# A change to a kernel

A Trainium2 kernel in raw Bass. Each change is traced through the code before it is run; then its result is given, and at the end why.

## The inputs

From the reference program:

~~~python
kernel_name = 'mk_recurrent_d1_jaxref_r8_d03f1b'
_drawn_inputs = setup_inputs
def setup_inputs(seed: int=0):
    np.random.seed(seed)
    _w = jnp.asarray
    def _L0_attn_setup():
        import jax, jax.numpy as jnp
        import numpy as np
        B, SQ, H = (2, 256, 256)
        NH = 16
        HN = H // NH
        key = jax.random.key(seed)
        ks = jax.random.split(key, 6)
        query = jax.random.normal(ks[0], (B, SQ, H), dtype=jnp.float32)
        k_in = jax.random.normal(ks[1], (B, SQ, H), dtype=jnp.float32)
        v_in = jax.random.normal(ks[2], (B, SQ, H), dtype=jnp.float32)
        Wqkv = jax.random.normal(ks[3], (3 * H, H), dtype=jnp.float32) * (1.0 / np.sqrt(H))
        Wproj = jax.random.normal(ks[4], (H, H), dtype=jnp.float32) * (1.0 / np.sqrt(H))
        bproj = jnp.zeros((H,), dtype=jnp.float32)
        return {'query': query, 'key': k_in, 'value': v_in, 'Wqkv': Wqkv, 'Wproj': Wproj, 'bproj': bproj}
    _L0_attn_in = _L0_attn_setup()
    def _L0_ffn_setup():
        import jax, jax.numpy as jnp
        import numpy as np
        L, N, E, H, K = (256, 8, 256, 1024, 8)
        key = jax.random.key(seed)
        ks = jax.random.split(key, 6)
        return {'x': jax.random.normal(ks[0], (L, N, E), dtype=jnp.float32), 'proj1': jax.random.normal(ks[1], (H, E), dtype=jnp.float32) * 0.02, 'proj1_bias': jax.random.normal(ks[2], (H,), dtype=jnp.float32) * 0.02, 'proj2': jax.random.normal(ks[3], (E, H), dtype=jnp.float32) * 0.02, 'proj2_bias': jax.random.normal(ks[4], (E,), dtype=jnp.float32) * 0.02, 'gate_w': jax.random.normal(ks[5], (E, K), dtype=jnp.float32)}
    _L0_ffn_in = _L0_ffn_setup()
    _d = {'L0_attn_query': _L0_attn_in['query'], 'L0_attn_key': _L0_attn_in['key'], 'L0_attn_value': _L0_attn_in['value'], 'L0_attn_Wqkv': _L0_attn_in['Wqkv'], 'L0_attn_Wproj': _L0_attn_in['Wproj'], 'L0_attn_bproj': _L0_attn_in['bproj'], 'L0_ffn_proj1': _L0_ffn_in['proj1'], 'L0_ffn_proj1_bias': _L0_ffn_in['proj1_bias'], 'L0_ffn_proj2': _L0_ffn_in['proj2'], 'L0_ffn_proj2_bias': _L0_ffn_in['proj2_bias'], 'L0_ffn_gate_w': _L0_ffn_in['gate_w']}
    _x0 = _d['L0_attn_query']
    _d['L0_attn_query'] = jax.random.normal(jax.random.fold_in(jax.random.key(seed), 1), (4, 256, 256), dtype=_x0.dtype)
    del _x0
    return _d
def setup_inputs(seed=0):
    import zlib
    import numpy as np
    out = dict(_drawn_inputs(seed))
    spreads = {'L0_attn_bproj': (0.0, 2.0)}
    factors = {'L0_attn_Wqkv': 6.253,
     'L0_attn_Wproj': 6.218,
     'L0_ffn_proj1': 5.661,
     'L0_ffn_proj1_bias': 8.0,
     'L0_ffn_proj2': 4.859,
     'L0_ffn_proj2_bias': 8.0}
    for name, (base, spread) in spreads.items():
        noise = np.random.default_rng([zlib.crc32(name.encode()), seed]).standard_normal(out[name].shape)
        drawn = base * np.exp(spread * noise) if base else spread * noise
        out[name] = jnp.asarray(drawn.astype(out[name].dtype))
    for name, factor in factors.items():
        out[name] = (out[name] * factor).astype(out[name].dtype)
    return out
~~~

## The kernel

This version passes the check below. Parts that the changes do not touch are left out, as marked.

~~~python
import concourse.bass as bass
from concourse import mybir
from contextlib import ExitStack
B, SQ, E = 4, 256, 256
NH, HN = 16, 16
F = 1024
P = 128
TOK = B * SQ
TT = TOK // P
HALF = TOK // 2
KC = E // P
FC = F // P
EPS = 1e-5
SCALE = HN ** -0.5
HP = NH // 2
GROUPS = B * 4
STK = 48
STM = STK + 2
WARM = 5
EARLY = TT // 2
ON_POOL = (2, 3, 4, 5, 6)
BY_ACT = (4, 6)
VW = HN + 1
TOGETHER = [(0, 1, 2), (3, 4, 5), (6, 7, 8), (9,), (10, 11)]
SPOTS = {("F2", 4): (6, 0), ("F2", 5): (7, 0), ("F2", 6): (6, 0), ("F2", 7): (7, 0),
# ... lines 26 to 30 left out
BESIDE = {("PV", 1): ("PV", 0), ("PV", 4): ("PV", 3), ("PV", 7): ("PV", 6), ("PV", 11): ("PV", 10),
          ("PJ", 1): ("PJ", 0), ("PJ", 3): ("PJ", 2)}
LAST = GROUPS - B
CHUNKS = (0, 2, 1, 3)
PAIRS = ([(j, b) for half in range(2) for j in range(2) for b in (2 * half, 2 * half + 1)]
         + [(j, b) for j in range(2, 4) for b in range(B)])
def build_order():
# ... lines 38 to 43 left out
    ffn = [("F2", u, part) for u in range(TT) for part in range(4)]
    filler = [("F1", n) for n in range(FC)] + [("V", 1, p) for p in range(2)]
    filler += ffn[:4 * TT // 2] + [("F1", n) for n in range(FC, 2 * FC)]
    units = [("S", w) for w in range(2 * GROUPS)]
    for ahead in (4, 2, 3, 3, 4, 4, 4, 3, 2, 3, 2):
        order += [filler.pop(0) for _ in range(ahead)] + [units.pop(0) for _ in range(min(3, len(units)))]
    assert not filler and not units
    for j in range(HP // 2):
        order.insert(order.index(("S", 2 * PAIRS.index((j, B - 1)) + 1)) + 1, ("MT", j))
    def st(n):
        return [("ST", w) for w in range(3 * n, min(3 * n + 3, 2 * GROUPS))]
    def f2(u, *parts):
        return [("F2", u, part) for part in parts]
    def pv(*groups):
        return [("PV", g) for g in groups]
    def pj(*tiles):
        return [("PJ", u, kc) for u in tiles for kc in range(KC)]
    def fin(*tiles):
        return [("FIN", u) for u in tiles]
# ... lines 63 to 68 left out
def layer_kernel(nc, x, wqkv, w1, b1, w2, b2, wp, bp, out):
    f32, f32r = mybir.dt.float32, mybir.dt.float32r
    ALU, ACT, AX = mybir.AluOpType, mybir.ActivationFunctionType, mybir.AxisListType
    order = build_order()
    def steps(*kinds):
        return [s for s in order if s[0] in kinds]
    ctx = ExitStack()
    with ctx:
        def sem(name):
            return ctx.enter_context(nc.semaphore(name))
        slab = 53184
        arena = ctx.enter_context(nc.sbuf_tensor("arena", [P, slab], f32))
        base = nc.sbuf_base - slab * 4
        used = [0]
        def at(name, shape, dtype, where=None):
            size = 4
            for n in shape[1:]:
                size *= n
            if where is None:
                where = used[0]
                used[0] += (size + 31) // 32 * 32
                assert used[0] <= slab * 4, (name, used[0])
            return nc.alloc_sbuf_tensor_at(name, shape, dtype, offset=base + where)
        KB = 1024
        hT_at = used[0]
        hTh = at("hTh", [P, FC, HALF], f32r)
        hTl_at = used[0]
        hTl = at("hTl", [P, FC, HALF], f32r)
        hG = at("hG", [P, FC, HALF], f32, hTl_at)
        xs = at("xs", [P, TT, E], f32, hT_at)
        stage_at = used[0]
        stage = at("stage", [P, 2, 4, 2, HALF], f32r)
        PT = at("PT", [P, 4, 2, 2, SQ], f32, stage_at)
        ctxn = at("ctxn", [P, KC, SQ], f32, stage_at + 16 * KB)
# ... lines 103 to 105 left out
        cTh = at("cTh", [P, 2, KC, SQ], f32r, stage_at + 24 * KB)
        cTl = at("cTl", [P, 2, KC, SQ], f32r, stage_at + 28 * KB)
        qs = at("qs", [P, HP, TOK], f32r)
        ks = at("ks", [P, HP, TOK], f32r)
        xTh_at = used[0]
        xTh = at("xTh", [P, KC, TOK], f32r)
        xTl_at = used[0]
        xTl = at("xTl", [P, KC, TOK], f32r)
        xb = at("xb", [P, TT, E], f32, xTh_at)
        fin = at("fin", [P, 4, E], f32, xTl_at)
        bg = at("bg", [P, 2, E], f32, xTl_at + 4 * KB)
        ctxT_last = at("ctxT_last", [P, KC, SQ], f32, xTl_at + 6 * KB)
        w1h_at = used[0]
        w1h = at("w1h", [P, KC, F], f32r)
        PT_more = at("PT_more", [P, 2, 2, 2, SQ], f32, w1h_at)
        w1l_at = used[0]
        w1l = at("w1l", [P, KC, F], f32r)
        w1_raw = at("w1_raw", [P, KC, F], f32, w1l_at)
        PT_last = at("PT_last", [P, 2, 2, 2, SQ], f32, w1l_at)
        w2_at = used[0]
        w2s = at("w2s", [P, FC, 2, E], f32r)
        w2_in_place = at("w2_in_place", [P, FC, 2, E], f32, w2_at)
        wps = at("wps", [P, KC, E], f32)
        wq_at = used[0]
        wqh = at("wqh", [P, 3, KC, E], f32r)
        wql_at = used[0]
        wql = at("wql", [P, 3, KC, E], f32r)
        wqkv_raw = at("wqkv_raw", [P, 3, KC, E], f32, hTl_at)
        gate = at("gate", [P, TT, E], f32, wq_at)
        yh = at("yh", [P, 2, E], f32, wq_at + 8 * KB)
        th = at("th", [P, 2, E], f32, wq_at + 10 * KB)
        VA = at("VA", [P, TT, NH, VW], f32)
        ident = at("ident", [P, P], f32)
        ones = at("ones", [2, SQ], f32)
        warm = at("warm", [P, HALF // 2], f32, stage_at + 28 * KB)
        cd = at("cd", [P, 3, SQ], f32)
        b1s = at("b1s", [P, FC], f32)
        b2s = at("b2s", [P, E], f32)
        bps = at("bps", [P, E], f32)
        stats = at("stats", [P, TT, 6], f32)
        mv = at("mv", [P, TT, 2], f32)
        veps = at("veps", [P, TT], f32)
        mhalf = at("mhalf", [P, TT], f32)
        rstd = at("rstd", [P, TT], f32)
        negm = at("negm", [P, HP // 2, 2, 2, B, 2], f32)
        mt = at("mt", [P, HP // 2, 32], f32)
        mm = at("mm", [P, HP // 2, 2, 32], f32r)
        rc = at("rc", [P, 3, SQ // 32], f32)
        bank = ctx.enter_context(nc.psum_tensor("bank", [P, 8, HALF], f32))
        x_in = [sem(f"x_in{b}") for b in range(B)]
        wqkv_in = [sem(f"wqkv_in{c}") for c in range(3)]
        w1_in, w2_in, wp_in, bias_in = (sem(n) for n in ("w1_in", "w2_in", "wp_in", "bias_in"))
        x_again = sem("x_again")
        stored = [sem(f"stored{u}") for u in range(TT)]
        ident_set, ident_ready, ones_ready, va_ones, mhalf_set = (
            sem(n) for n in ("ident_set", "ident_ready", "ones_ready", "va_ones", "mhalf_set"))
        wqk_hi, wqk_lo, wv_hi, wv_lo, w1_hi, w1_lo, w2_hi, w2_lo = (
            sem(n) for n in ("wqk_hi", "wqk_lo", "wv_hi", "wv_lo", "w1_hi", "w1_lo", "w2_hi", "w2_lo"))
        stats_done, mv_done, veps_done, rstd_done, xn_done = (
            sem(n) for n in ("stats_done", "mv_done", "veps_done", "rstd_done", "xn_done"))
        xt_made, xt_hi, xt_lo = sem("xt_made"), sem("xt_hi"), sem("xt_lo")
        qk_made, qk_hi, qk_lo = sem("qk_made"), sem("qk_hi"), sem("qk_lo")
        v_made, v_out, f1_made, gelu_done = sem("v_made"), sem("v_out"), sem("f1_made"), sem("gelu_done")
        h_hi, h_lo, warm_set = sem("h_hi"), sem("h_lo"), sem("warm_set")
        stacked = [[sem(f"stacked{h}{q}") for q in range(2)] for h in range(2)]
        ones_rows = sem("ones_rows")
        s_made, max_done, st_made, exp_done = sem("s_made"), sem("max_done"), sem("st_made"), sem("exp_done")
        mt_done, m_hi, m_lo = sem("mt_done"), sem("m_hi"), sem("m_lo")
        m_rows = [sem(f"m_rows{j}") for j in range(HP // 2)]
        pv_made, cd_out, rc_done, norm_done, norm_pool = (
            sem(n) for n in ("pv_made", "cd_out", "rc_done", "norm_done", "norm_pool"))
        turned, ct_hi, ct_lo, wp_hi, wp_lo = (sem(n) for n in ("turned", "ct_hi", "ct_lo", "wp_hi", "wp_lo"))
        f2_made, f2_out, b2_half, yh_side, yh_done, yh_part, yh_pool, th_done, gate_done, gate_part, gate_pool, bg_done, xb_done = (
            sem(n) for n in ("f2_made", "f2_out", "b2_half", "yh_side", "yh_done", "yh_part", "yh_pool", "th_done",
                              "gate_done", "gate_part",
                              "gate_pool", "bg_done", "xb_done"))
        pj_made, gated, fin_done, fin_pool = sem("pj_made"), sem("gated"), sem("fin_done"), sem("fin_pool")
        first_f1 = order.index(("F1", 0))
        def banks():
            home, free, taken, turn, count = {}, {}, {}, 0, {}
            for n, s in enumerate(order):
                kind = s[0]
                if kind in ("MT", "GATE", "TURN", "FIN", "KEEP"):
                    continue
                if kind == "QA":
                    home[s] = (4 + s[1],)
                    continue
                if kind == "F2" and s[1] < EARLY and s[2] > 0:
                    continue
                late = s[:2] in SPOTS
                if kind == "XT":
                    home[s] = (2 * (s[1] % 2), 2 * (s[1] % 2) + 1)
                elif kind == "S":
                    home[s] = (2 * (s[1] % 3), 2 * (s[1] % 3) + 1)
                elif kind == "ST":
                    home[s] = (2 * ((s[1] + 2) % 3), 2 * ((s[1] + 2) % 3) + 1)
                elif late:
                    home[s] = (SPOTS[s[:2]][0],)
                else:
                    home[s] = (4 + turn % 4,) if n < first_f1 else (6 + turn % 2,)
                    turn += 1
                beside = BESIDE.get(s[:2])
                free[s] = list(dict.fromkeys(w for k in home[s] for who, w in taken.get(k, ()) if who != beside))
                whole = not late or kind == "PV" or s[2] == (KC - 1 if kind == "PJ" else 3)
                if whole:
                    count[kind] = count.get(kind, 0) + 1
                done = {"XT": xt_lo, "QK": qk_lo, "V": v_out, "F1": gelu_done, "F2": yh_done if late else f2_out,
                        "S": max_done, "ST": exp_done, "PV": cd_out, "PJ": gated}[kind]
                for k in home[s]:
                    taken[k] = [e for e in taken.get(k, ()) if e[0] == beside]
                    if whole:
                        value = count[kind] * (KC if kind == "XT" else 1) - (EARLY if kind == "F2" and late else 0)
                        taken[k].append((s[:2], (done, value)))
            return home, free
        home, free = banks()
        def bank_of(*s):
            return bank[:, home[s][0], :]
        def spot(kind, n):
            k, half = SPOTS[kind, n]
            return bank[:, k, half * E:(half + 1) * E]
        def exp_of(w):
            place = w % 8
            return PT[:, place] if place < 4 else PT_more[:, place - 4] if place < 6 else PT_last[:, place - 6]
        def sums_of(u):
            return gate[:, EARLY + 2 * (u % 2):EARLY + 2 * (u % 2) + 2]
        def scores_of(*s):
            return bank[:, home[s][0]:home[s][0] + 2, :].rearrange("p a (q c) -> p a q c", q=2)
        def ctx_of(j):
            return ctxT_last if j == HP // 2 - 1 else ctxT
        def quarter(w, c, q):
            return w[:, c].rearrange("p k (q g r) -> p k q g r", q=2, r=4)[:, :, q]
        def as_loaded(c, q):
            return wqkv_raw[:, c].rearrange("p k (g q r) -> p k g q r", q=2, r=4)[:, :, :, q]
        out_t = out.rearrange("(b p t) e -> p b t e", p=P, t=2)
        def store(engine, queue, u):
            if u in ON_POOL:
                engine.wait_ge(fin_pool, ON_POOL.index(u) + 1)
            else:
                engine.wait_ge(fin_done, u + 1 - len([n for n in ON_POOL if n < u]))
            queue.dma_start(out_t[:, u // 2, u % 2, :], fin[:, u % 4, :]).then_inc(stored[u], 16)
        def halves_of(g):
            kc, odd = divmod(g % B, 2)
            return ctxn[:, kc, :].rearrange("p (c r) -> p c r", r=32)[:, :, HN * odd:HN * (odd + 1)]
        def by_rows(n):
            return cd[:, n, :].rearrange("p (c r) -> p c r", r=32)
        block = ctx.enter_context(nc.Block())
        @block.sync
        def _(sp):
# ... lines 254 to 270 left out
            for q in range(2):
                for h in range(2):
                    cols = slice(h * HALF, (h + 1) * HALF)
                    for i, stack, parts in ((q, qs, (0, 0, 1)), (2 + q, ks, (0, 1, 0))):
                        sp.wait_ge(qk_hi, 4 * h + CHUNKS.index(i) + 1)
# ... lines 276 to 283 left out
            for par in range(2):
                sp.dma_start(ks[64 * par + STK:64 * par + STM, :, :].bitcast(f32)
                             .rearrange("p h (b t) -> p (h b) t", t=SQ),
                             ones[0:2, None, :].to_broadcast([2, HP * B, SQ])).then_inc(ones_rows, 16)
            for j in range(HP // 2):
                if j == 2:
                    sp.wait_ge(f1_made, 2 * FC)
                    sp.dma_start(xb[:].rearrange("p (b t) e -> p b (t e)", t=2), x_t).then_inc(x_again, 16)
                sp.wait_ge(m_hi, j + 1)
                sp.wait_ge(m_lo, j + 1)
                for m in range(4):
                    for part in range(2):
                        rows = qs[STK + part:P:64, 2 * j:2 * j + 2, :].rearrange("a h (g t) -> a (h g) t", t=P)
                        sp.dma_start(rows[:, :, 32 * m:32 * m + 32].bitcast(f32),
                                     mm[32 * m:32 * m + 32, j, part, :].bitcast(f32)).then_inc(m_rows[j], 16)
            for u in range(TT):
# ... lines 300 to 304 left out
        def _(pool):
# ... lines 306 to 312 left out
            def rsqrt(b):
                pool.wait_ge(veps_done, b + 1)
                nc.gpsimd.tensor_tensor(rstd[:, 2 * b:2 * b + 2], veps[:, 2 * b:2 * b + 2],
                                        mhalf[:, 2 * b:2 * b + 2], ALU.pow).then_inc(rstd_done, 1)
# ... lines 317 to 331 left out
            for kc in range(KC):
                pool.wait_ge(w1_hi, kc + 1)
                nc.gpsimd.tensor_tensor(w1l[:, kc, :], w1_raw[:, kc, :], w1h[:, kc, :].bitcast(f32),
                                        ALU.subtract).then_inc(w1_lo, 1)
            def early_gate(u):
# ... lines 337 to 348 left out
            def split_maxima(j):
                pool.wait_ge(mt_done, j + 1)
                nc.gpsimd.tensor_copy(mm[:, j, 0, :], mt[:, j, :]).then_inc(m_hi, 1)
                pool.wait_ge(m_hi, j + 1)
                nc.gpsimd.tensor_tensor(mm[:, j, 1, :], mt[:, j, :], mm[:, j, 0, :].bitcast(f32),
                                        ALU.subtract).then_inc(m_lo, 1)
            for n in range(2 * FC):
                if n in (3, 4):
                    pool.wait_ge(w2_hi, n - 2)
                    fs = slice(4 * (n - 3), 4 * (n - 3) + 4)
                    nc.gpsimd.tensor_tensor(w2s[:, fs, 1, :], w2_in_place[:, fs, 1, :], w2s[:, fs, 0, :].bitcast(f32),
                                            ALU.subtract).then_inc(w2_lo, 1)
# ... lines 361 to 376 left out
            def add_bias(u):
                if u < EARLY:
                    pool.wait_ge(gate_pool, u + 1)
                else:
                    pool.wait_ge(gate_done, u - EARLY + 1)
                if u >= 2:
                    pool.wait_ge(xb_done, u - 1)
                nc.gpsimd.tensor_tensor(bg[:, u % 2, :], gate[:, u, :], bps[:], ALU.mult).then_inc(bg_done, 1)
                pool.wait_ge(bg_done, u + 1)
                nc.gpsimd.tensor_tensor(xb[:, u, :], xb[:, u, :], bg[:, u % 2, :], ALU.add).then_inc(xb_done, 1)
            n_gate = 0
            for s in order[order.index(("ST", 0)):]:
                if s[0] == "TURN":
# ... lines 390 to 393 left out
                    nc.gpsimd.tensor_copy(cTh[:, j % 2, kc, :], ctxT[:, kc, :]).then_inc(ct_hi, 1)
                if s[0] == "PV" and s[1] >= LAST:
                    n = s[1] - LAST
                    slot = n % 3
                    pool.wait_ge(rc_done, len(TOGETHER) + n + 1)
                    pool.wait_ge(turned, LAST // 2 - KC + n // 2 + 1)
                    nc.gpsimd.tensor_tensor(halves_of(s[1]), by_rows(slot)[:, :, 0:HN],
                                            rc[:, slot, :, None].to_broadcast([P, SQ // 32, HN]),
                                            ALU.mult).then_inc(norm_pool, 1)
                if s[0] == "FIN" and s[1] in ON_POOL:
                    u = s[1]
                    pool.wait_ge(gated, u + 1)
                    pool.wait_ge(xb_done, u + 1)
                    nc.gpsimd.tensor_tensor(fin[:, u % 4, :], fin[:, u % 4, :], xb[:, u, :], ALU.add).then_inc(fin_pool, 1)
                last = 4 if s == ("ST", 0) else s[1] if s[0] == "F2" and s[2] == 3 else TT if s[0] == "GATE" else 0
                while n_gate < last:
                    add_bias(n_gate)
                    n_gate += 1
        @block.scalar
        def _(act):
            act.wait_ge(warm_set, 1)
            nc.scalar.activation(rc[0:1, 0, 0:1], warm[0:1, 0:1], ACT.Gelu)
            def high_wqk(c):
                act.wait_ge(wqkv_in[c], 16)
                for q in range(2):
                    nc.scalar.activation(quarter(wqh, c, q), as_loaded(c, q), ACT.Copy).then_inc(wqk_hi, 1)
            high_wqk(0)
            n_qk = n_v = n_f1 = late = 0
            for s in order:
                if s[0] == "XT":
                    b = s[1]
                    act.wait_ge(xt_made, b + 1)
                    for kc in range(KC):
                        nc.scalar.activation(xTh[:, kc, b * SQ:(b + 1) * SQ], bank[:, home[("XT", b)][kc], 0:SQ],
                                             ACT.Copy).then_inc(xt_hi, 1)
                    if b == 0:
                        high_wqk(1)
                        act.wait_ge(wqkv_in[2], 16)
                        nc.scalar.activation(wqh[:, 2], wqkv_raw[:, 2], ACT.Copy).then_inc(wv_hi, 1)
                elif s[0] == "QK":
                    h, i = s[1:]
                    act.wait_ge(qk_made, n_qk + 1)
                    nc.scalar.activation(stage[:, h, i, 0, :], bank_of(*s), ACT.Copy,
                                         scale=SCALE if i < 2 else 1.0).then_inc(qk_hi, 1)
                    n_qk += 1
                    if n_qk in (2, 4):
                        act.wait_ge(w1_in, 16)
                        kc = n_qk // 2 - 1
                        nc.scalar.activation(w1h[:, kc, :], w1_raw[:, kc, :], ACT.Copy).then_inc(w1_hi, 1)
                elif s[0] == "V":
                    h, p = s[1:]
                    act.wait_ge(v_made, n_v + 1)
                    tt = 4 * h + 2 * p
                    nc.scalar.activation(VA[:, tt:tt + 2, :, 0:HN],
                                         bank_of(*s).rearrange("p (t n d) -> p t n d", t=2, d=HN),
                                         ACT.Copy).then_inc(v_out, 1)
                    n_v += 1
                elif s[0] == "F1":
                    f = s[1] % FC
                    if n_f1 == 0:
                        act.wait_ge(bias_in, 48)
                        act.wait_ge(xt_made, B)
                    if n_f1 in (3, 4):
                        act.wait_ge(w2_in, 16)
                        fs = slice(4 * (n_f1 - 3), 4 * (n_f1 - 3) + 4)
                        nc.scalar.activation(w2s[:, fs, 0, :], w2_in_place[:, fs, 1, :], ACT.Copy).then_inc(w2_hi, 1)
                    if n_f1 == FC:
                        act.wait_ge(f2_made, TT // 2)
                    if n_f1 == FC + 6:
                        act.wait_ge(wp_in, 128)
                        act.wait_ge(stacked[1][0], 192)
                        act.wait_ge(stacked[1][1], 192)
                        nc.scalar.activation(wph[:], wps[:], ACT.Copy).then_inc(wp_hi, 1)
                    act.wait_ge(f1_made, n_f1 + 1)
                    nc.scalar.activation(hG[:, f, :], bank_of(*s), ACT.Gelu,
                                         bias=b1s[:, f:f + 1]).then_inc(gelu_done, 1)
                    n_f1 += 1
                    act.wait_ge(gelu_done, n_f1)
                    nc.scalar.activation(hTh[:, f, :], hG[:, f, :], ACT.Copy).then_inc(h_hi, 1)
                elif s[0] == "ST":
                    w = s[1]
                    act.wait_ge(st_made, w + 1)
                    if w < 4:
                        act.wait_ge(stacked[0][0], 192)
                        act.wait_ge(stacked[0][1], 192)
                    if 4 <= w < 8:
                        act.wait_ge(f1_made, 2 * FC)
                    if w >= 8:
                        act.wait_ge(pv_made, (w - 8) // 2 + 1)
                    nc.scalar.activation(exp_of(w), scores_of(*s), ACT.Exp).then_inc(exp_done, 1)
                    if late and w % 3 == 2:
                        act.wait_ge(yh_done, late - EARLY + 1)
                        if late >= EARLY + 2:
                            act.wait_ge(gate_done, late - EARLY - 1)
                        else:
                            act.wait_ge(gate_pool, late - 1)
                        nc.scalar.activation(th[:, late % 2, :], yh[:, late % 2, :], ACT.Tanh).then_inc(th_done, 1)
                        late = 0
                elif s[0] == "F2" and s[2] == 3 and s[1] < EARLY:
                    u = s[1]
                    if u == 0:
                        act.wait_ge(v_made, 4)
                    act.wait_ge(f2_made, u + 1)
                    if u >= 2:
                        act.wait_ge(gate_pool, u - 1)
                    nc.scalar.activation(sums_of(u).rearrange("p a e -> p (a e)"), bank_of("F2", u, 0), ACT.Copy,
                                         scale=0.5).then_inc(f2_out, 1)
                    act.wait_ge(yh_pool, u + 1)
                    nc.scalar.activation(th[:, u % 2, :], sums_of(u)[:, 0], ACT.Tanh).then_inc(th_done, 1)
                elif s[0] == "F2" and s[2] == 3:
                    late = s[1]
            for u in BY_ACT:
                store(act, act, u)
        @block.vector
        def _(dve):
            def norm_stats(b):
                dve.wait_ge(x_in[b], 16)
                for t in (2 * b, 2 * b + 1):
                    nc.vector.bn_stats(stats[:, t, :], xs[:, t, :]).then_inc(stats_done, 1)
            def norm_eps(b):
                for t in (2 * b, 2 * b + 1):
                    dve.wait_ge(stats_done, t + 1)
                    nc.vector.bn_aggr(mv[:, t, :], stats[:, t, :]).then_inc(mv_done, 1)
                dve.wait_ge(mv_done, 2 * b + 2)
                nc.vector.tensor_scalar_add(veps[:, 2 * b:2 * b + 2], mv[:, 2 * b:2 * b + 2, 1],
                                            EPS).then_inc(veps_done, 1)
            def norm_apply(b):
                dve.wait_ge(rstd_done, b + 1)
                for t in (2 * b, 2 * b + 1):
                    nc.vector.tensor_scalar(xs[:, t, :], xs[:, t, :], mv[:, t, 0:1], rstd[:, t:t + 1],
                                            ALU.subtract, ALU.mult).then_inc(xn_done, 1)
            def turn_back(g):
                j, kc = g // B, g % B // 2
                if g < LAST:
                    dve.wait_ge(norm_done, g + 1)
                else:
                    dve.wait_ge(norm_pool, g - LAST + 1)
                if 1 <= j < HP // 2 - 1:
                    dve.wait_ge(ct_lo, KC * (j - 1) + kc + 1)
                nc.vector.transpose(ctx_of(j)[:, kc, :], ctxn[:, kc, :]).then_inc(turned, 1)
            def finish_gate(u):
                dve.wait_ge(gate_pool, EARLY)
                dve.wait_ge(yh_done, u - EARLY + 1)
                dve.wait_ge(th_done, u + 1)
                nc.vector.scalar_tensor_tensor(gate[:, u, :], th[:, u % 2, :], 1.0, yh[:, u % 2, :],
                                               ALU.add, ALU.mult).then_inc(gate_done, 1)
# ... lines 540 to 550 left out
            for s in order:
                if s[0] == "XT":
                    b = s[1]
                    cols = slice(b * SQ, (b + 1) * SQ)
                    for kc in range(KC):
                        dve.wait_ge(xt_hi, KC * b + kc + 1)
                        nc.vector.tensor_tensor(xTl[:, kc, cols], bank[:, home[("XT", b)][kc], 0:SQ],
                                                xTh[:, kc, cols].bitcast(f32), ALU.subtract).then_inc(xt_lo, 1)
                    if b == 0:
                        norm_apply(1)
# ... lines 561 to 563 left out
                    if b == 1:
                        norm_apply(2)
                        norm_eps(3)
                elif s[0] == "QK":
                    h, i = s[1:]
                    dve.wait_ge(qk_hi, n_qk + 1)
                    nc.vector.scalar_tensor_tensor(stage[:, h, i, 1, :], bank_of(*s),
                                                   SCALE if i < 2 else 1.0, stage[:, h, i, 0, :].bitcast(f32),
                                                   ALU.mult, ALU.subtract).then_inc(qk_lo, 1)
                    n_qk += 1
                    if n_qk == 1:
                        norm_apply(3)
                elif s == ("F1", 4):
                    dve.wait_ge(bias_in, 48)
                    nc.vector.tensor_scalar(b2s[:], b2s[:], 0.5, None, ALU.mult).then_inc(b2_half, 1)
                elif s[0] == "S":
                    j, b = PAIRS[s[1] // 2]
                    dve.wait_ge(s_made, s[1] + 1)
                    nc.vector.tensor_reduce(negm[:, j, :, s[1] % 2, b, :], scores_of(*s),
                                            axis=AX.X, op=ALU.max, negate=True).then_inc(max_done, 1)
                elif s[0] == "MT":
                    j = s[1]
                    dve.wait_ge(max_done, 2 * (PAIRS.index((j, B - 1)) + 1))
                    nc.vector.transpose(mt[:, j, :], negm[:, j].rearrange("p a h b q -> p (a h b q)")).then_inc(mt_done, 1)
                elif s[0] == "PV" and s[1] >= LAST:
                    n = s[1] - LAST
                    slot = n % 3
# ... lines 591 to 597 left out
                    if n == 2:
                        turn_back(s[1] - 1)
                elif s[0] == "PV" and s[1] in (t[-1] for t in TOGETHER):
                    turn, groups = next((n, t) for n, t in enumerate(TOGETHER) if t[-1] == s[1])
                    if groups[0] == 0:
                        dve.wait_ge(stacked[1][0], 192)
                        dve.wait_ge(stacked[1][1], 192)
                    else:
                        dve.wait_ge(norm_done, groups[0])
                    for n, g in enumerate(groups):
                        dve.wait_ge(pv_made, g + 2 if BESIDE.get(("PV", g + 1)) == ("PV", g) else g + 1)
                        nc.vector.transpose(cd[:, n, :], spot("PV", g)).then_inc(cd_out, 1)
                    tv = cd[:].rearrange("p n (c r) -> p n c r", r=32)
                    dve.wait_ge(cd_out, groups[-1] + 1)
                    nc.vector.reciprocal(rc[:, 0:len(groups)], tv[:, 0:len(groups), :, HN]).then_inc(rc_done, 1)
                    dve.wait_ge(rc_done, turn + 1)
                    for n, g in enumerate(groups):
                        j, b = divmod(g, B)
# ... lines 616 to 621 left out
                        if odd:
                            turn_back(g)
                elif s[0] == "F2" and s[2] == 3 and s[1] >= EARLY:
                    u = s[1]
                    if u == EARLY:
                        dve.wait_ge(b2_half, 1)
                    dve.wait_ge(f2_made, u + 1)
                    if u >= EARLY + 2:
                        dve.wait_ge(gate_done, u - EARLY - 1)
                    else:
                        dve.wait_ge(gate_pool, u - 1)
                    nc.vector.scalar_tensor_tensor(yh[:, u % 2, :], bank_of("F2", u, 0)[:, E:2 * E], 0.5, b2s[:],
                                                   ALU.mult, ALU.add).then_inc(yh_side, 1)
                    dve.wait_ge(yh_side, u - EARLY + 1)
                    nc.vector.scalar_tensor_tensor(yh[:, u % 2, :], bank_of("F2", u, 0)[:, 0:E], 0.5, yh[:, u % 2, :],
                                                   ALU.mult, ALU.add).then_inc(yh_done, 1)
                    if u > EARLY:
                        finish_gate(u - 1)
                elif s[0] == "GATE":
                    finish_gate(TT - 1)
                elif s[0] == "TURN":
                    kc, j = s[1:]
                    dve.wait_ge(ct_hi, KC * j + kc + 1)
                    nc.vector.tensor_tensor(cTl[:, j % 2, kc, :], ctxT[:, kc, :],
                                            cTh[:, j % 2, kc, :].bitcast(f32), ALU.subtract).then_inc(ct_lo, 1)
                elif s[0] == "PJ" and s[2] == KC - 1:
                    u = s[1]
                    dve.wait_ge(pj_made, u + 2 if BESIDE.get(("PJ", u + 1)) == ("PJ", u) else u + 1)
                    if u < EARLY:
                        dve.wait_ge(gate_pool, u + 1)
                    else:
                        dve.wait_ge(gate_done, u - EARLY + 1)
                    if 4 <= u < TT - 1:
                        dve.wait_ge(stored[u - 4], 16)
                    nc.vector.tensor_tensor(fin[:, u % 4, :] if u < TT - 1 else spot("PJ", u), spot("PJ", u),
                                            gate[:, u, :], ALU.mult).then_inc(gated, 1)
                    if u == 4:
                        turn_back(GROUPS - 1)
                elif s[0] == "FIN" and s[1] not in ON_POOL:
                    u = s[1]
                    dve.wait_ge(gated, u + 1)
                    dve.wait_ge(xb_done, u + 1)
                    if u == TT - 1:
                        dve.wait_ge(stored[u - 4], 16)
                    nc.vector.tensor_tensor(fin[:, u % 4, :], fin[:, u % 4, :] if u < TT - 1 else spot("PJ", u),
                                            xb[:, u, :], ALU.add).then_inc(fin_done, 1)
        @block.tensor
        def _(pe):
            def product(dst, lhs, rhs, chunks, first=True, last=True, rhs_hi=None, lhs_lo=None, rhs_lo=None,
                        passes=((0, 0), (1, 0), (0, 1))):
                todo = [(kc, a, b) for a, b in passes for kc in chunks]
                for n, (kc, a, b) in enumerate(todo):
                    if rhs_hi and (a, b) == (0, 0):
                        pe.wait_ge(rhs_hi[0], rhs_hi[1] + kc + 1)
                    if rhs_lo and (a, b) == (0, 1):
                        pe.wait_ge(rhs_lo[0], rhs_lo[1] + kc + 1)
                    if lhs_lo and (a, b, kc) == (1, 0, chunks[0]):
                        pe.wait_ge(*lhs_lo)
                    m = nc.tensor.matmul(dst, lhs(kc, a), rhs(kc, b), start=first and n == 0,
                                         stop=last and n == len(todo) - 1)
                return m
            def wait_free(s):
                for done, value in free[s]:
                    pe.wait_ge(done, value)
            def warm_up():
                for _ in range(WARM):
                    nc.tensor.matmul(bank[:, 7, 0:HALF // 2], warm[:, 0:P], warm[:], start=True, stop=True)
            def project(s, at, width, **passes):
                i = s[2]
                cols = slice(at, at + width)
                seen = KC * (cols.stop // SQ - 1)
                return product(bank_of(*s)[:, at % HALF:at % HALF + width],
                               lambda kc, a: (wqh, wql)[a][:, i // 2, kc, (i % 2) * P:(i % 2 + 1) * P],
                               lambda kc, a: (xTh, xTl)[a][:, kc, cols], range(KC),
                               rhs_hi=(xt_hi, seen), lhs_lo=(wqk_lo, i + 1), rhs_lo=(xt_lo, seen), **passes)
            pe.wait_ge(warm_set, 1)
            warm_up()
            pe.wait_ge(ident_ready, 1)
            for s in order:
                if s[0] == "XT":
                    b = s[1]
                    wait_free(s)
                    for t in range(2):
                        pe.wait_ge(xn_done, 2 * b + t + 1)
                        for kc in range(KC):
                            last = nc.tensor.transpose(bank[:, home[("XT", b)][kc], 0:SQ][:, t * P:(t + 1) * P],
                                                       xs[:, 2 * b + t, kc * P:(kc + 1) * P], ident[:])
                    last.then_inc(xt_made, 1)
                elif s[0] == "KEEP":
                    nc.tensor.matmul(bank[:, s[1], 0:P], warm[:, 0:P], warm[:, 0:P], start=True, stop=True)
                elif s[0] == "QA":
                    pe.wait_ge(wqk_hi, s[1] + 1)
                    end = (1, 0) if s[1] >= 2 else (0, 1)
                    project(("QK", 0, s[1]), 0, SQ, passes=(s[2:],), first=s[2:] == (0, 0), last=s[2:] == end)
                elif s[0] == "QK":
                    h, i = s[1:]
                    pe.wait_ge(wqk_hi, i + 1)
                    wait_free(s)
                    last = project(s, h * HALF + (SQ if h == 0 else 0), SQ if h == 0 else HALF)
                    last.then_inc(qk_made, 1)
                elif s[0] == "V":
                    h, p = s[1:]
                    pe.wait_ge(wv_lo, 1)
                    wait_free(s)
                    for t in range(2):
                        c = (4 * h + 2 * p + t) * P
                        last = product(bank_of(*s)[:, t * E:(t + 1) * E],
                                       lambda kc, a: (xTh, xTl)[a][:, kc, c:c + P],
                                       lambda kc, a: (wqh, wql)[a][:, 2, kc, :], range(KC))
                    last.then_inc(v_made, 1)
                elif s[0] == "F1":
                    h, f = divmod(s[1], FC)
                    pe.wait_ge(w1_hi, 2)
                    wait_free(s)
                    product(bank_of(*s),
                            lambda kc, a: (w1h, w1l)[a][:, kc, f * P:(f + 1) * P],
                            lambda kc, a: (xTh, xTl)[a][:, kc, h * HALF:(h + 1) * HALF], range(KC),
                            lhs_lo=(w1_lo, 2)).then_inc(f1_made, 1)
                elif s[0] == "S":
                    j, b = PAIRS[s[1] // 2]
                    hp = 2 * j + s[1] % 2
                    if s[1] % 2 == 0 and (j, b) in ((0, 0), (0, 2), (2, 0), (2, 2)):
                        pe.wait_ge(stacked[b // 2][j // 2], 192)
                    wait_free(s)
                    for qt in range(2):
                        for par in range(2):
                            rows = slice(64 * par, 64 * par + STK)
                            c = b * SQ + qt * P
                            last = nc.tensor.matmul(scores_of(*s)[:, par, qt, :], qs[rows, hp, c:c + P],
                                                    ks[rows, hp, b * SQ:(b + 1) * SQ], start=True, stop=True)
                    last.then_inc(s_made, 1)
                elif s[0] == "ST":
                    j, b = divmod(s[1] // 2, B)
                    hp = 2 * j + s[1] % 2
                    if b == 0 and s[1] % 2 == 0:
                        pe.wait_ge(m_rows[j], 128)
                        pe.wait_ge(ones_rows, 32)
                    wait_free(s)
                    for kt in range(2):
                        for par in range(2):
                            rows = slice(64 * par, 64 * par + STM)
                            c = b * SQ + kt * P
                            last = nc.tensor.matmul(scores_of(*s)[:, par, kt, :], ks[rows, hp, c:c + P],
                                                    qs[rows, hp, b * SQ:(b + 1) * SQ], start=True, stop=True)
                    last.then_inc(st_made, 1)
                elif s[0] == "F2":
                    u, part = s[1:]
                    fs = range(2 * part, 2 * part + 2)
                    c = (u % 4) * P
                    pe.wait_ge(h_lo, FC * (u // 4) + fs[-1] + 1)
                    if part == 0:
                        pe.wait_ge(w2_lo, 2)
                    if part == 0 or u >= EARLY:
                        wait_free(s)
                    for fc in fs:
                        for low in ((False, True) if fc < FC - 1 else (True, False)):
                            if low:
                                m = nc.tensor.matmul(bank_of("F2", u, 0)[:, 0:E], hTl[:, fc, c:c + P], w2s[:, fc, 0, :],
                                                     start=False, stop=False)
                            else:
                                m = nc.tensor.matmul(bank_of("F2", u, 0), hTh[:, fc, c:c + P],
                                                     w2s[:, fc].rearrange("p a e -> p (a e)"),
                                                     start=fc == 0, stop=fc == FC - 1)
                    if part == 3:
                        m.then_inc(f2_made, 1)
                elif s[0] == "PV":
                    g = s[1]
                    j, b = divmod(g, B)
                    pe.wait_ge(exp_done, 2 * g + 2)
                    if g == 0:
                        pe.wait_ge(v_out, 4)
                        pe.wait_ge(va_ones, 1)
                        pe.wait_ge(gelu_done, 2 * FC)
                    wait_free(s)
                    for kt in range(2):
                        for m in range(4):
                            w = 2 * g + m // 2
                            last = nc.tensor.matmul(spot("PV", g)[32 * m:32 * m + VW, :], VA[:, 2 * b + kt, 4 * j + m, :],
                                                    exp_of(w)[:, m % 2, kt, :], start=(kt == 0), stop=(kt == 1))
                    last.then_inc(pv_made, 1)
                elif s[0] == "PJ":
                    u, kc = s[1:]
                    j, qt = divmod(u, 2)
                    if u == 0:
                        pe.wait_ge(wp_lo, 1)
                    wait_free(s)
                    if j == HP // 2 - 1:
                        pe.wait_ge(turned, KC * j + kc + 1)
                        last = nc.tensor.matmul(spot("PJ", u), ctx_of(j)[:, kc, qt * P:(qt + 1) * P],
                                                wps[:, kc, :], start=kc == 0, stop=kc == KC - 1)
                    else:
                        pe.wait_ge(ct_hi, KC * j + kc + 1)
                        last = product(spot("PJ", u),
                                       lambda k, a: (cTh, cTl)[a][:, j % 2, k, qt * P:(qt + 1) * P],
# ... lines 816 to 820 left out
def kernel(**inputs):
# ... lines 822 to 829 left out
    def chunks(wt):
        return np.ascontiguousarray(wt.reshape(-1, P, wt.shape[1]).transpose(1, 0, 2))
# ... lines 832 to 843 left out
    args = [nc.dram_tensor(n, v.shape, f32, kind="ExternalInput").ap() for n, v in arrays.items()]
    out = nc.dram_tensor("out", (TOK, E), f32, kind="ExternalOutput").ap()
# ... lines 846 to 849 left out
~~~

## The check

Each version is built for the chip and then run in the instruction-level simulator with its race detector on. The run must end, and the outputs must be finite and agree with the reference within bounds. A version can fail by a data race, a semaphore race, a deadlock, NaN or inf, wrong values, a read of memory that it has not written, or a refusal by the build. The simulator fills memory that was never written with NaN and refuses most reads of bytes that still belong to an earlier tile.

## Change 1, to the kernel above

~~~diff
--- before.py
+++ after.py
@@ -168,7 +168,7 @@
         v_made, v_out, f1_made, gelu_done = sem("v_made"), sem("v_out"), sem("f1_made"), sem("gelu_done")
         h_hi, h_lo, warm_set = sem("h_hi"), sem("h_lo"), sem("warm_set")
         stacked = [[sem(f"stacked{h}{q}") for q in range(2)] for h in range(2)]
-        ones_rows = sem("ones_rows")
+        ones_rows, f1_half = sem("ones_rows"), sem("f1_half")
         s_made, max_done, st_made, exp_done = sem("s_made"), sem("max_done"), sem("st_made"), sem("exp_done")
         mt_done, m_hi, m_lo = sem("mt_done"), sem("m_hi"), sem("m_lo")
         m_rows = [sem(f"m_rows{j}") for j in range(HP // 2)]
@@ -729,6 +729,28 @@
                                        lambda kc, a: (xTh, xTl)[a][:, kc, c:c + P],
                                        lambda kc, a: (wqh, wql)[a][:, 2, kc, :], range(KC))
                     last.then_inc(v_made, 1)
+                elif s in (("F1", 2), ("F1", 3)):
+                    if s[1] == 3:
+                        continue
+                    both = (s, ("F1", 3))
+                    for one in both:
+                        wait_free(one)
+                    for turn in range(2):
+                        if turn == 1:
+                            pe.wait_ge(f1_half, 2)
+                        for a, b in ((0, 0), (1, 0), (0, 1)):
+                            for kc in range(KC):
+                                for half in range(2):
+                                    one = both[turn ^ half]
+                                    rows = slice(64 * half, 64 * half + 64)
+                                    n = (a, b, kc)
+                                    m = nc.tensor.matmul(bank_of(*one),
+                                                         (w1h, w1l)[a][rows, kc, one[1] * P:(one[1] + 1) * P],
+                                                         (xTh, xTl)[b][rows, kc, 0:HALF],
+                                                         start=turn == 0 and n == (0, 0, 0),
+                                                         stop=turn == 1 and n == (0, 1, KC - 1))
+                                    if n == (0, 1, KC - 1):
+                                        m.then_inc(f1_made if turn == 1 else f1_half, 1)
                 elif s[0] == "F1":
                     h, f = divmod(s[1], FC)
                     pe.wait_ge(w1_hi, 2)
~~~

### Trace

1. Hunks in order.
 - Hunk 1 adds a semaphore `f1_half` next to `ones_rows`.
 - Hunk 2 adds a branch on the tensor engine's queue for `("F1", 2)` and `("F1", 3)`, placed ahead of the generic F1 branch. It touches the two PSUM banks of those steps, reads `w1h`, `w1l`, `xTh`, `xTl` in 64-row halves, and increments `f1_half` and `f1_made`. No other engine's code is altered.

2. `f1_half`. Its only increments are `m.then_inc(f1_made if turn == 1 else f1_half, 1)` at turn 0, and its only wait is `pe.wait_ge(f1_half, 2)`. At turn 0 the condition `n == (0, 1, KC - 1)` holds once for each half, giving two increments. Both are issued before the wait on the same queue, so the wait can be met. The branch body runs once, because `("F1", 3)` takes `continue`. Nothing reuses the name.

3. Banks of the two steps. From `first_f1` on, the non-late steps that reach the `else` take `(6 + turn % 2,)`. The filler list starts with F1 0 to 7 and the first `ahead` is 4, so F1 0 to 3 stand consecutively. Their banks alternate between 6 and 7, so F1 2 has the bank of F1 0 and F1 3 has the bank of F1 1. Part of `build_order` is left out, but `filler` is printed.

4. Does waiting for both banks up front deadlock? `free[("F1", 2)]` is `(gelu_done, 1)` and `free[("F1", 3)]` is `(gelu_done, 2)`. ScalarE reaches gelu 0 and 1 after `f1_made` 1 and 2, which the generic branch posts for F1 0 and F1 1. Those steps come earlier on the queue, and the `n_f1 in (3, 4)` wait on `w2_in` comes after gelu 1. The waits can be met.

5. Waits dropped against the generic branch: `pe.wait_ge(w1_hi, 2)` and `lhs_lo=(w1_lo, 2)`. F1 0 and F1 1 executed both earlier on the same queue, and semaphore values here only rise. `xTh` and `xTl` over columns 0 to 511 were already read by F1 0 without further waits, and the new reads cover the same columns. These operands are ordered.

6. Arithmetic and flags. For turn 0:
 - half 0 gives `both[0]`, so F1 2 gets rows 0-63;
 - half 1 gives `both[1]`, so F1 3 gets rows 64-127.

 For turn 1:
 - half 0 gives `both[1]`, so F1 3 gets rows 0-63;
 - half 1 gives `both[0]`, so F1 2 gets rows 64-127.

 Each bank therefore sums all 128 rows over kc 0 and 1 and the three hi/lo passes, 12 half-matmuls in all. `start` is true only at turn 0 with `n == (0, 0, 0)`, once per bank. The sum equals that of `product`. Column slices `one[1] * P` pick the right f in either case.

7. Are the new operands legal? Both sides slice partitions 0-63 or 64-127 alike, starting at 0 or 64, which are permitted row positions. The output is 128 partitions by 512 fp32, one bank. The kernel's S step already uses row starts 0 and 64 with the same f32r type.

8. Can two row tiles write one bank at once? The Trainium skill states under PSUM that TensorE writes from different row tiles of one tiling mode into one bank and quadrant collide unless synchronised. Within a turn each half has its own bank. Between turns the halves swap banks, and `pe.wait_ge(f1_half, 2)` holds turn 1 until both last turn-0 matmuls complete. That wait closes it.

9. Now the increments at turn 1, with their order. The innermost loop is `for half in range(2)`. At the final triple `(0, 1, 1)`:
 - half 0 issues first: `one = both[1 ^ 0]`, F1 3, and its matmul carries `f1_made` +1, taking it from 2 to 3.
 - half 1 issues second: `one = both[1 ^ 1]`, F1 2, taking it from 3 to 4.

 So value 3 means that F1 3 is complete, and value 4 that F1 2 is complete.

10. Who consumes value 3? ScalarE follows `order`: at F1 2, `n_f1` is 2, so it executes `act.wait_ge(f1_made, n_f1 + 1)`, i.e. at least 3, then `nc.scalar.activation(hG[:, f, :], bank_of(*s), ACT.Gelu, ...)` with s = `("F1", 2)`. That reads F1 2's bank. Does any other wait cover F1 2's last matmul? The `n_f1 == 0`, `n_f1 in (3, 4)`, `FC` and `FC + 6` conditions do not apply at 2. The preceding `act.wait_ge(gelu_done, n_f1)` concerns F1 1. Nothing else stands between.

11. Does completion order save it? The skill's TensorE page says that matmuls complete in program order. That makes the increment to 3 arrive before, not after, completion of F1 2's final matmul, the instruction issued just behind it. Value 3 implies only that F1 2's matmuls up to `(0, 1, 0)` of half 1 are done. The last write, `xTl` times `w1h` with kc 1 on rows 64-127, is unordered with the gelu read. It covers the whole bank, so the overlap is full. This is an unsynchronised PSUM read against a TensorE write in the same bank.

12. Does the same swap hurt F1 3? ScalarE waits for `f1_made >= 4`, which follows both last matmuls; F1 3 is safe. Later waits such as `f1_made >= 2 * FC` keep their totals, since the pair still adds 2. The bank reuse by F1 4 waits on `gelu_done` 3, which follows the early read rather than the final matmul by semaphore, but that reuse is on the tensor queue itself.

13. Is it a semaphore race instead? All `f1_made` increments come from one engine in program order, and value 3 can only be the F1 3 matmul. The wait is met by a definite increment; it is merely the wrong one for the bank that is read.

14. Weighing. Sums, flags, bank choice, the row-tile hand-over and the waits all hold. The fault is the exchanged completion order at turn 1: the gelu of F1 2 reads its bank on the count posted by F1 3, while F1 2's last accumulation has no ordering before that read. The missing order exists on every schedule, so the race detector should report it before any value comparison. The unordered term itself is a small low-part correction. The forecast is a data race on the bank of F1 2.

Verdict before the run: it fails with a data race (chance of passing: 5 in 100).

### Result

The version failed with a data race.

~~~text
PsumBankConflict: PSUM bank conflict (core 0): Activation READ(bank) and the earlier PE WRITE(bank) both use PSUM bank 6, partitions 0-31, and nothing orders them: the earlier instruction is PE instruction #155 and engine Activation is only synchronized with PE instructions through #154.
Prior Instruction I-1337 :  PE Matmult out=[dt.float32@bank_set+3072:[[4096, 128], [1, 512]]] in=[dt.float32r@xTl_64_set+132096:[[2048, 64], [1, 512]], dt.float32r@w1h_69_set+132352:[[2048, 64], [1, 128]]] start_tensor_calc=False stop_tensor_calc=True tile_size=(64, 128) tile_position=(64, 0)  update:S[f1_made]++1
Current Instruction I-516 : ACT Activation wait:S[f1_made]>=3 out=[dt.float32@hG_51_set+1024:[[4096, 128], [1, 512]]] in=[dt.float32@bank_set+3072:[[4096, 128], [1, 512]], dt.float32@b1s_88_set+2:[[8, 128], [1, 1]], 1, 0] func=ActivationFunctionType.Gelu  update:S[gelu_done]++1
~~~

## Trying a fix

Steps 9 to 11 found it: the Gelu, I-516, waits for `f1_made` >= 3, which PE #154 posts for F1 3, while I-1337 (#155, rows 64-127) still writes bank 6. Turn 1 must issue F1 2's half first, since ScalarE consumes `f1_made` in `order`.

~~~diff
--- before.py
+++ after.py
@@ -741,5 +741,5 @@
                         for a, b in ((0, 0), (1, 0), (0, 1)):
                             for kc in range(KC):
-                                for half in range(2):
+                                for half in (turn, 1 - turn):
                                     one = both[turn ^ half]
                                     rows = slice(64 * half, 64 * half + 64)
~~~

At turn 1 the halves now run 1, 0, so `both[turn ^ half]` gives F1 2 and then F1 3. Count 3 marks F1 2 complete and count 4 marks F1 3. Each bank keeps its 12 half-matmuls, its flags and the `f1_half` hand-over; only the order between two banks changes. The remaining risk is a fault that the first message hid, for example in the paired row tiles, but banks and waits appear sound. Chance of passing: 92 in 100.

The patched version passed the check.

The run confirms that issuing F1 2's half first at turn 1 cures the race in the simulator; the patched version was not run on a chip. Keeping the issue order and letting the Gelu of F1 2 wait for count 4 would, by the printed code, order the read too, so the swap is not the only cure. The swap adds no wait. It keeps the paired row tiles and the `f1_half` hand-over, and gives up no part of the change. The branch posts `f1_made` at one place, so the printed code shows no second line to mend.

## Why change 1 failed

The deciding rule is that a count in a shared semaphore covers a reader only if the matmul that posts it ends the group in the bank being read or completes after the matmul that ends it. Before the change `product(...)` for each F1 step ended with its own `then_inc(f1_made, 1)`, so the counts rose in the `order` that ScalarE follows.

The Trainium skill supplies the rest: a ScalarE read and a TensorE write in one bank and quadrant at once raise `PSUM_COLLISION`, with wrong data, and concurrent row tiles start about 4 ns apart. On a chip the window may therefore be short; how often it is hit was not run.

The trace in hindsight. Steps 9 to 11 decided it, and the result bears them out. #155 reads `xTl` and `w1h` at offsets 132096 and 132352; less 64 rows of 2048 these are 1024 and 1280, so kc 1 and f 2, as step 11 named. Bank offset 3072 is 6 times 512, one of the two banks of step 3. Step 3 rests on the partly unprinted `build_order`, and bank 6 is confirmed. No printed message shows that the check tests the row-tile hand-over through `f1_half`, so step 8 rests on the code and the rule that it cites, not on the pass. The size of the unordered term in step 14 was not run.

To carry over. When a change interleaves two accumulation groups that post to one counting semaphore, list which group's last matmul posts each value and check that the group in the bank that each consumer reads has ended by the value it waits for.
